# A change to a kernel

A Trainium2 kernel in raw Bass. Each change is traced through the code before it is run; then its result is given, and at the end why.

## The inputs

From the reference program:

~~~python
kernel_name = 'mk_macaron_d2_jaxref_r8_5f0de3'
~~~

The reference program's inputs, by name, type and shape:

~~~text
L0_attn_tokens: float32 [4, 512, 128]
L0_attn_norm_w: float32 [128]
L0_attn_Wq: float32 [128, 1024]
L0_attn_Wkv: float32 [128, 2048]
L0_attn_Wout: float32 [1024, 128]
L0_attn_Wg: float32 [128, 16]
L0_ffn_W1: float32 [512, 128]
L0_ffn_b1: float32 [512]
L0_ffn_W2: float32 [128, 512]
L0_ffn_b2: float32 [128]
L1_attn_ln_gamma: float32 [128]
L1_attn_ln_beta: float32 [128]
L1_attn_w_qkv: float32 [3072, 128]
L1_attn_w_out: float32 [128, 1024]
L1_attn_b_out: float32 [128]
L1_ffn_Wg: float32 [128, 8]
L1_ffn_bg: float32 [8]
L1_ffn_W1: float32 [8, 128, 512]
L1_ffn_W2: float32 [8, 512, 128]
L1_ffn_W3: float32 [8, 128, 512]
~~~

## The kernel

This version passes the check below. Parts that the changes do not touch are left out, as marked.

~~~python
import math
from contextlib import ExitStack
import concourse.bass as bass
from concourse import mybir
from concourse.bass import ds
F32 = mybir.dt.float32
F16 = mybir.dt.float16
BF16 = mybir.dt.bfloat16
I32 = mybir.dt.int32
U32 = mybir.dt.uint32
ALU = mybir.AluOpType
ACT = mybir.ActivationFunctionType
AX = mybir.AxisListType
PHASES = ("ffn", "attn0", "ffn", "moe", "attn1", "moe")
def macaron_block(nc: bass.Bass, ins, out, phases):
    tokens = ins["L0_attn_tokens"]
    NB, SEQ, D = tokens.shape
    P = 128
    TOK = NB * SEQ
    NT = TOK // P
    TPB = SEQ // P
    CH = 512
    NCH = TOK // CH
    TPC = CH // P
    INNER = ins["L0_attn_Wq"].shape[1]
    HEADS = ins["L0_attn_Wg"].shape[1]
    DH = INNER // HEADS
    PAIRS = HEADS // 2
    ITEMS = NB * PAIRS
    DFF = ins["L0_ffn_W1"].shape[0]
    FB = DFF // P
    EXPERTS, _, H = ins["L1_ffn_W1"].shape
    HB = H // P
    TOPK = 2
    ETILES = (TOPK * TOK + EXPERTS * (P - 1)) // P
    W_UP = 64.0
    LN_EPS = 1e-5
    RMS_EPS = 2.0 ** -23
    Q_UP = W_UP * DH ** -0.5
    EXP_LIFT = 4.0
    NEG = -1e30
    assert (P, CH, 2 * DH, TPC, TPB, HB) == (128, 512, 128, 4, 4, 4) and D == P
    ctx = ExitStack()
    with ctx:
        def sb(name, shape, dt):
            return ctx.enter_context(nc.sbuf_tensor(name, shape, dt))
        def sem(name):
            return ctx.enter_context(nc.semaphore(name))
        X = sb("X", [P, NT, D], F32)
        XN = sb("XN", [P, NT, D], F32)
        XTh = sb("XTh", [P, TOK], F16)
        XTl = sb("XTl", [P, TOK], F16)
        T32 = sb("T32", [P, CH], F32)
# ... lines 54 to 61 left out
        before = sb("before", [P, P], F16)
# ... lines 63 to 73 left out
        gamma = sb("gamma", [P, 1], F32)
        beta = sb("beta", [P, 1], F32)
# ... lines 76 to 78 left out
        fsm = sb("fsm", [P, 2, 4], F32)
# ... lines 80 to 109 left out
        ARENA = 22320
        GRING = 3
        XRING = 4
        YRING = 4
# ... lines 114 to 137 left out
        RING = 4
        QKh = carve([RING, 2, CH], F16)
        QKl = carve([RING, 2, CH], F16)
        VH = carve([RING, TPB, 2, DH + 2], F16)
        VL = carve([RING, TPB, 2, DH], F16)
        PCOLS = 1280
        P32 = carve([2, PCOLS], F32)
        PH = carve([2, 2, PCOLS], F16)
        PL = carve([2, 2, PCOLS], F16)
        NM = carve([2, CH], F16)
        MX = carve([TPB, 2, DH], F16)
# ... lines 149 to 153 left out
        MX_DONE = (0, 2, 6, 8)
        used[0] = 0
        used[0] = 18224
        Yt = carve([NCH, TOPK, TPC, D], F32)
# ... lines 158 to 169 left out
        XG = carve([XRING, D], F32)
# ... lines 171 to 185 left out
        SA = carve([2, H], F32)
        G32 = carve([2, H], F32)
        GH = carve([GRING, HB, P], F16)
        GL = carve([GRING, HB, P], F16)
        YS = carve([YRING, D], F32)
        ps = ctx.enter_context(nc.psum_tensor("ps", [P, 8, CH], F32))
        x_rows = nc.dram_tensor("x_rows", (TOK, D), F32).ap()
        y_rows = nc.dram_tensor("y_rows", (TOPK * TOK + ETILES * P, D), F32).ap()
# ... lines 194 to 203 left out
        s_dve_step = sem("dve_step")
# ... lines 205 to 220 left out
        s_ln_tp = sem("ln_tp")
        s_ln_hi = sem("ln_hi")
# ... lines 223 to 230 left out
        s_x_half = sem("x_half")
        s_x_moe = sem("x_moe")
# ... lines 233 to 271 left out
        s_x_rows = sem("x_rows")
# ... lines 273 to 286 left out
        s_y_got = [sem("y_got0"), sem("y_got1"), sem("y_got2"), sem("y_got3")]
        def moved(m, slot, t):
            return 16 * (m * ((ETILES + XRING - 1 - slot) // XRING) + (t + XRING - 1 - slot) // XRING)
        def stepper(eng, chain):
            n = [0]
            def step(ins):
                n[0] += 1
                ins.then_inc(chain, 1)
                eng.wait_ge(chain, n[0])
            return step
# ... lines 297 to 302 left out
        def staged(i):
            return stage[:, i // 2, (i % 2) * INNER:(i % 2 + 1) * INNER]
# ... lines 305 to 316 left out
        def quarter(q):
            i, e = q // 4, q % 4
            return stage[:, i % 2, e * H:(e + 1) * H], experts[i][1][:, e], experts[i][2][:, e]
        NORM_ORDER = ((0, 0), (0, 1), (0, 2), (0, 3), (1, 0), (1, 1), (1, 2), (1, 3), (2, 0), (3, 0), (2, 1), (3, 1),
                      (2, 2), (3, 2), (2, 3), (3, 3), (4, 0), (4, 1), (4, 2), (4, 3), (5, 0), (5, 1), (5, 2), (5, 3))
        NORM_NO = {nc_: i + 1 for i, nc_ in enumerate(NORM_ORDER)}
        TP_BANK = {(0, 0): 2, (0, 1): 3, (0, 2): 2, (0, 3): 3, (1, 0): 2, (3, 2): 2, (2, 3): 3, (3, 3): 2, (4, 0): 2,
                   (5, 3): 2}
        NORM_IN_ATTENTION = (1, 4)
        NORM_ON_DVE = ((2, 3), (3, 3), (4, 0), (5, 3))
        STATS = ({0: (1, 1), 1: (1, 2), 2: (1, 3), 11: (2, 0), 18: (3, 0), 19: (2, 1), 26: (3, 1), 27: (2, 2), 34: (3, 2),
                  35: (2, 3)},
                 {0: (4, 1), 1: (4, 2), 2: (4, 3), 11: (5, 0), 19: (5, 1), 27: (5, 2), 35: (5, 3)})
        FILL = ({0: ("down", 0, 3), 2: ("turn", 1, 1), 3: ("turn", 1, 2), 4: ("turn", 1, 3), 5: ("gate", 0, 1),
                 6: ("gate", 0, 2), 7: ("gate", 0, 3), 13: ("turn", 2, 0), 18: ("down", 1, 0), 20: ("turn", 3, 0),
                 21: ("turn", 2, 1), 26: ("down", 1, 1), 27: ("route", 0, 0), 28: ("turn", 3, 1), 29: ("turn", 2, 2),
                 34: ("down", 1, 2), 35: ("route", 0, 1)},
                {2: ("turn", 4, 1), 3: ("turn", 4, 2), 4: ("turn", 4, 3), 13: ("turn", 5, 0), 14: ("route", 1, 0),
                 21: ("turn", 5, 1), 22: ("route", 1, 1), 29: ("turn", 5, 2), 30: ("route", 1, 2)})
        for c in range(3):
            for k in range(FB):
                FILL[0][14 + 8 * c + k] = ("up", c, k)
        def fill(a, t):
            return FILL[a].get(t, (None, None, None))
        def fill_read(a, t):
            kind, n, c = fill(a, t)
            if kind == "turn":
                return s_ln_lo, NORM_NO[n, c]
            if kind == "up":
                return s_h_lo, NCH * FB + FB * n + c + 1
            if kind == "down":
                return s_x_ffn, NCH * n + c + 1
            if kind == "gate":
                return s_g_exp, c + 1
            return s_r_lg, NCH * n + c + 1
        def tp_bank(n, c):
            return TP_BANK.get((n, c), 1)
        def up_bank(f, c, k):
            if f == 0:
                return (6, 7, 0, 1)[k]
            return 4 + k if c == NCH - 1 else 1
        def dn_bank(f, c):
            return 4 + c % 2 if f == 0 else 1
        def gate_bank(c):
            return 3 if c == 0 else 1
        def route_bank(m, c):
            return 0 if c == NCH - 1 or (m, c) == (0, 2) else 1
        def quarters(t):
            return (t - 2,) if 2 <= t < 26 else ()
        def late_k(a, t):
            p, m, s, v, o = items(t)
            return p is not None and s is not None and not fill(a, t)[0]
        def hidden(f, c, k):
            u = NCH * FB * f + FB * c + k
            if f == 0:
                return u, HH_0[:, c % 2, k, :], HL_0[:, c % 2, k, :]
            return u, HH_1[:, k, :], HL_1[:, k, :]
        def halves(f, c):
            return (HH_0[:, c % 2], HL_0[:, c % 2]) if f == 0 else (HH_1, HL_1)
        LAGS = (0, 1, 2, 3, 4)
        TURNS = ITEMS + LAGS[-1]
        def items(t):
            return tuple(t - lag if 0 <= t - lag < ITEMS else None for lag in LAGS)
        def seq_of(j):
            return j // PAIRS
        def run_items(body):
            for t in range(TURNS):
                body(t)
        MAX_UNITS = (((3, 0),), ((2, 0), (0, 3 * P)), ((1, 0),))
        EXP_UNITS = (((0, 0),), ((1, 0), (3, 3 * P)), ((2, 0),))
        UNIT_AT = (0, CH, 2 * CH)
        UNIT_W = (CH, CH, 2 * P)
        KEY_AT = {k: UNIT_AT[u] + at for u, unit in enumerate(EXP_UNITS) for k, at in unit}
        TLAGS = (0, 1, 2, 3)
        OUT_LAG = 8
        def run_tiles(m, stages):
            for t in range(ETILES + TLAGS[-1]):
                for f, lag in zip(stages, TLAGS):
                    if f is not None and 0 <= t - lag < ETILES:
                        f(t - lag, ETILES * m + t - lag)
        def second_weights(i):
            bank = ps[:, 1 + i % 4, :]
            if i < 6:
                h_, l_, up = ((WQh, WQl, Q_UP), (WKh, WKl, W_UP), (WVh, WVl, W_UP))[i // 2]
                c = CH * (i % 2)
                return h_[:, c:c + CH], l_[:, c:c + CH], bank, up
            c = 4 * (i - 6)
            return WOh[:, c:c + 4], WOl[:, c:c + 4], bank.rearrange("p (c n) -> p c n", c=4), W_UP
        block = ctx.enter_context(nc.Block())
        @block.sync
        def _(sp):
            small = ((normw[:], ins["L0_attn_norm_w"].rearrange("(p a) -> p a", a=1)),
# ... lines 409 to 412 left out
                     (bgate[:], ins["L1_ffn_bg"].partition_broadcast(P)))
            sp.dma_start(f_in[:, 0], ins["L0_ffn_W1"].rearrange("(c p) d -> p c d", p=P)).then_inc(s_f_in, 16)
            sp.dma_start(f_in[:, 1], ins["L0_ffn_W2"].rearrange("p (c f) -> p c f", c=FB)).then_inc(s_f_in, 16)
            x_in = tokens.rearrange("b (t p) d -> p (b t) d", p=P)
            for c in range(1, NCH):
                sp.dma_start(X[:, TPC * c:TPC * (c + 1), :], x_in[:, TPC * c:TPC * (c + 1), :]).then_inc(s_x_in[c], 16)
            for dst, src in small:
                sp.dma_start(dst, src, allow_slow_non_contiguous=True).then_inc(s_small_in, 16)
            for i, (src, dst, _, _, _) in enumerate(heads):
                sp.dma_start(dst, src).then_inc(s_wa_in[i], 16)
            sp.dma_start(wg_in[:, 0:HEADS], ins["L0_attn_Wg"]).then_inc(s_wa_in[4], 16)
            sp.dma_start(wg_in[:, HEADS:HEADS + EXPERTS], ins["L1_ffn_Wg"]).then_inc(s_wa_in[4], 16)
            for i, (src, hi, lo) in enumerate(experts):
                if i == 0:
                    sp.wait_ge(s_wa_lo, 2)
                elif i == 1:
                    sp.wait_ge(s_lo_pool, 2)
                else:
                    sp.wait_ge(s_lo_pool, 2 + 4 * (i - 1))
                if len(src.shape) == 4:
                    dst = stage[:, i % 2, :].rearrange("p (e c d) -> p e c d", e=4, c=HB)
                else:
                    dst = stage[:, i % 2, :].rearrange("p (e h) -> p e h", e=4)
                sp.dma_start(dst, src).then_inc(s_e_in[i % 2], 16)
            sp.wait_ge(s_lo_pool, 2 + 4 * len(experts))
            flat = stage[:].rearrange("p a b -> p (a b)")
            sp.dma_start(flat[:, 0:3 * INNER].rearrange("p (c d) -> p c d", d=D), wqkv1).then_inc(s_w1_in, 16)
            sp.dma_start(flat[:, 3 * INNER:4 * INNER], wout1).then_inc(s_w1_in, 16)
            def moe(n, m):
                rows = x_rows.rearrange("(t p) d -> p t d", p=P)
                for c in range(NCH):
                    sp.wait_ge(s_ln_xn, NORM_NO[n, c])
                    sp.dma_start(rows[:, TPC * c:TPC * (c + 1), :], XN[:, TPC * c:TPC * (c + 1), :]
                                 ).then_inc(s_x_rows, 16)
                for k in range(YRING):
                    sp.wait_ge(s_y_out[k], moved(m, k, ETILES))
                for c in range(NCH):
                    for j in range(TOPK):
                        at = j * TOK + c * CH
                        sp.dma_start(Yt[:, c, j],
                                     y_rows[at:at + CH].rearrange("(t p) d -> p t d", p=P)).then_inc(s_y_got[c], 16)
            moe(3, 0)
            moe(5, 1)
            x_out = out.rearrange("b (t p) d -> p (b t) d", p=P)
            for c in range(NCH):
                sp.wait_ge(s_x_moe, TOPK * (NCH + c + 1))
                sp.dma_start(x_out[:, TPC * c:TPC * (c + 1), :], X[:, TPC * c:TPC * (c + 1), :]).then_inc(s_out_done, 16)
            sp.wait_ge(s_out_done, 16 * NCH)
        @block.gpsimd
        def _(pool):
# ... lines 463 to 472 left out
            g.memset(unit[32:33], 1.0 / W_UP).then_inc(s_b1_set, 1)
            pool.wait_ge(s_b1_set, 1)
            def rstd_of(n, c):
                pool.wait_ge(s_ln_mv, NORM_NO[n, c])
                t4 = slice(TPC * c, TPC * (c + 1))
                mean, var = mv[:, t4, 0], mv[:, t4, 1]
                twice = {1: RMS_EPS, 4: LN_EPS}.get(n)
                on_act = (n, c) not in NORM_ON_DVE
                if on_act:
                    g.tensor_scalar(pw[:, 1, t4], mean, -1.0, None, ALU.mult)
                if twice is None:
                    step(g.tensor_scalar(pw[:, 0, t4], var, LN_EPS, None, ALU.add))
                else:
                    step(g.tensor_scalar(pw[:, 0, t4], var, 1.0 + twice, LN_EPS * twice, ALU.mult, ALU.add))
                root = g.tensor_tensor(rstd[:, t4], pw[:, 0, t4], neghalf[:, t4], ALU.pow)
                if on_act:
                    step(root)
                    g.tensor_tensor(shift[:, t4], pw[:, 1, t4], rstd[:, t4], ALU.mult).then_inc(s_ln_rstd, 1)
                else:
                    root.then_inc(s_ln_rstd, 1)
            def base_add(n, c, row):
                pool.wait_ge(s_ln_xn, NORM_NO[n, c])
                xs = X[:, TPC * c:TPC * (c + 1), :]
                g.tensor_tensor(xs, xs, row.unsqueeze(1).broadcast_to([P, TPC, D]), ALU.add).then_inc(s_x_based, 1)
            def head_low(i):
                _, src, hi, lo, _ = heads[i]
                pool.wait_ge(s_e_up, i - 1)
                g.tensor_tensor(lo, src, hi, ALU.subtract).then_inc(s_lo_pool, 1)
            def quarter_low(q):
                src, hi, lo = quarter(q)
                pool.wait_ge(s_e_up, 2 + q + 1)
                g.tensor_tensor(lo, src, hi, ALU.subtract).then_inc(s_lo_pool, 1)
            def attention_set():
                g.memset(MX, 0.0)
                g.memset(VH, 1.0).then_inc(s_att_set, 1)
            def attention_masks():
                step(g.memset(sel[:], 0.0))
                step(g.memset(sel[0:1], 1.0))
                step(g.memset(sel[DH:DH + 1], 1.0))
                step(g.memset(mask_qk[:], 0.0))
                step(g.memset(mask_kq[:], 0.0))
                g.affine_select(out=mask_qk[:, CH - P:CH], in_=mask_qk[:, CH - P:CH], pattern=[[-1, P]],
                                compare_op=ALU.is_ge, fill=NEG, base=0, channel_multiplier=1)
                step(g.affine_select(out=mask_kq[:], in_=mask_kq[:], pattern=[[1, P]], compare_op=ALU.is_ge, fill=NEG,
                                     base=0, channel_multiplier=-1))
                step(g.tensor_copy(identb[:], ident[:]))
            def routing_tables():
                step(g.memset(onesh[:], 1.0))
                g.affine_select(out=before[:], in_=onesh[:], pattern=[[1, P]], compare_op=ALU.is_gt, fill=0.0,
                                base=0, channel_multiplier=-1)
                g.iota(iota_e[:], pattern=[[0, NT], [1, EXPERTS]], base=0, channel_multiplier=0,
                       allow_small_or_imprecise_dtypes=True)
                g.iota(T32[:, 0:P], pattern=[[1, P]], base=0, channel_multiplier=0, allow_small_or_imprecise_dtypes=True)
                g.iota(T32[:, P:P + NT], pattern=[[P, NT]], base=1, channel_multiplier=1,
                       allow_small_or_imprecise_dtypes=True)
                g.iota(pad_row[:], pattern=[[P, ETILES]], base=TOPK * TOK + 1, channel_multiplier=1,
                       allow_small_or_imprecise_dtypes=True)
                step(g.memset(upto[:], 1.0))
                step(g.tensor_copy(row_no[:], T32[:, 0:P]))
                step(g.tensor_copy(tile_no[:], T32[:, 0:ETILES]))
                step(g.tensor_copy(token_1[:], T32[:, P:P + NT]))
                step(g.affine_select(out=upto[:], in_=upto[:], pattern=[[1, EXPERTS], [-1, EXPERTS]],
                                     compare_op=ALU.is_ge, fill=0.0, base=0, channel_multiplier=0))
            for c in range(NCH):
                rstd_of(0, c)
            pool.wait_ge(s_small_in, 16 * 6)
            step(g.tensor_scalar(b2h[:], b2h[:], 0.5, None, ALU.mult))
            base_add(0, 0, b2h[:])
# ... lines 541 to 547 left out
            def attention(a):
                def body(t):
                    p, m, s, v, o = items(t)
                    if s is not None:
                        j = ITEMS * a + s
                        b = s & 1
                        for u in range(3):
                            cols = slice(UNIT_AT[u], UNIT_AT[u] + UNIT_W[u])
                            if u == 0:
                                pool.wait_ge(s_ph_act, j + 1)
                            else:
                                pool.wait_ge(s_ex_p, 3 * j + u + 1)
                                g.tensor_copy(PH[:, b, :, cols], P32[:, :, cols]).then_inc(s_ph_pool, 1)
                                pool.wait_ge(s_ph_pool, 2 * j + u)
                            g.tensor_tensor(PL[:, b, :, cols], P32[:, :, cols], PH[:, b, :, cols], ALU.subtract
                                            ).then_inc(s_pl, 1)
                    if a == 0 and t == 0:
                        head_low(3)
                        routing_tables()
                    if a == 0:
                        for q in quarters(t):
                            quarter_low(q)
                    if t - 2 in STATS[a]:
                        n, c = STATS[a][t - 2]
                        if n == 2:
                            base_add(n, c, b2h[:])
                        if n == 4:
                            base_add(n, c, bout[:])
                    if t in STATS[a]:
                        rstd_of(*STATS[a][t])
                run_items(body)
            def moe(m):
                pool.wait_ge(s_r_index, m + 1)
                pool.wait_ge(s_x_rows, 16 * NCH * (m + 1))
                def gather(t):
                    if t >= XRING:
                        pool.wait_ge(s_t_ps, ETILES * m + t - XRING + 1)
                    g.indirect_dma_start(XG[:, t % XRING, :], None, x_rows,
                                         bass.IndirectOffsetOnAxis(ap=row_i[:, 0, t:t + 1], axis=0)
                                         ).then_inc(s_xg_in[t % XRING], 16)
                def scatter(t):
                    pool.wait_ge(s_y_sb, ETILES * m + t + 1)
                    g.indirect_dma_start(y_rows, bass.IndirectOffsetOnAxis(ap=row_i[:, 1, t:t + 1], axis=0),
                                         YS[:, t % YRING, :], None).then_inc(s_y_out[t % YRING], 16)
                for u in range(ETILES + OUT_LAG):
                    if u < ETILES:
                        gather(u)
                    if u >= OUT_LAG:
                        scatter(u - OUT_LAG)
            attention(0)
            base_add(2, 3, b2h[:])
            rstd_of(3, 3)
            moe(0)
            rstd_of(4, 0)
            attention_set()
            base_add(4, 0, bout[:])
            attention(1)
            moe(1)
        @block.scalar
        def _(act):
            a_ = nc.scalar
            a_.dma_start(X[:, 0:TPC, :], tokens.rearrange("b (t p) d -> p (b t) d", p=P)[:, 0:TPC, :]).then_inc(s_x_in[0], 16)
            for r in (0, 32):
                a_.dma_start(T32[r:r + 1], ins["L0_ffn_b1"].rearrange("(a n) -> a n", a=1)).then_inc(s_b1_in, 16)
            def normed(n, c):
                act.wait_ge(s_ln_rstd, NORM_NO[n, c])
                for t in range(TPC * c, TPC * (c + 1)):
                    ins_ = a_.activation(XN[:, t, :], X[:, t, :], ACT.Identity, scale=rstd[:, t:t + 1],
                                         bias=shift[:, t:t + 1])
                ins_.then_inc(s_ln_xn, 1)
            def turned_x(n, c):
                act.wait_ge(s_ln_tp, NORM_NO[n, c])
                o = XTh[:, c * CH:(c + 1) * CH]
                bank = ps[:, tp_bank(n, c), :]
                if n == 1:
                    ins_ = a_.activation(o, bank, ACT.Copy, scale=normw[:])
                elif n == 4:
                    ins_ = a_.activation(o, bank, ACT.Identity, scale=gamma[:], bias=beta[:])
                else:
                    ins_ = a_.activation(o, bank, ACT.Copy)
                ins_.then_inc(s_ln_hi, 1)
            def hidden_high(f, c, k):
                u, hi, _ = hidden(f, c, k)
                act.wait_ge(s_up_ps, u + 1)
                if f == 0 and c >= 2:
                    act.wait_ge(s_dn_ps, c - 1)
                if f == 1 and c >= 1:
                    act.wait_ge(s_dn_ps, NCH + c)
                a_.activation(hi, ps[:, up_bank(f, c, k), :], ACT.Relu).then_inc(s_h_hi, 1)
            def ternary(k):
                act.wait_ge(s_f_tp, k + 1)
                a_.activation((F1, F2)[k][:].rearrange("p a b -> p (a b)"), ps[:, 1 + 3 * k, :], ACT.Copy
                              ).then_inc(s_f_got, 1)
            def gate_exp(c):
                act.wait_ge(s_g_ps, c + 1)
                a_.activation(gates[:, TPC * c:TPC * (c + 1), :].rearrange("p a b -> p (a b)"),
                              ps[:, gate_bank(c), 0:TPC * HEADS], ACT.Exp, scale=-1.0 / W_UP).then_inc(s_g_exp, 1)
            def head_high(i):
                _, src, hi, _, up = heads[i]
                act.wait_ge(s_wa_in[i], 16)
                ins_ = a_.activation(hi, src, ACT.Copy, scale=up)
                if i < 2:
                    ins_.then_inc(s_wa_hi, 1)
                else:
                    a_.activation(src, src, ACT.Copy, scale=up).then_inc(s_e_up, 1)
            def quarter_high(q):
                src, hi, _ = quarter(q)
                act.wait_ge(s_e_in[q // 4 % 2], 16 * (q // 8 + 1))
                a_.activation(hi, src, ACT.Copy, scale=W_UP)
                a_.activation(src, src, ACT.Copy, scale=W_UP).then_inc(s_e_up, 1)
            b1r = b1t[:].rearrange("p a b -> p (a b)")
            act.wait_ge(s_b1_set, 1)
# ... lines 660 to 686 left out
            act.wait_ge(s_wa_in[4], 32)
            a_.activation(WGh[:], wg_in[:, 0:HEADS], ACT.Copy, scale=W_UP).then_inc(s_wa_hi, 1)
            a_.activation(RGh[:], wg_in[:, HEADS:HEADS + EXPERTS], ACT.Copy, scale=W_UP).then_inc(s_wa_hi, 1)
            head_high(2)
            gate_exp(0)
            def attention(a):
                base = a * ITEMS
                act.wait_ge(s_att_set, a + 1)
                def body(t):
                    p, m, s, v, o = items(t)
                    def exps(u):
                        j = base + s
                        act.wait_ge(s_st_ps, 3 * j + u + 1)
                        if s >= 1:
                            act.wait_ge(s_pl, 3 * j - 3 + u + 1)
                        a_.activation(P32[:, :, UNIT_AT[u]:UNIT_AT[u] + UNIT_W[u]], ps[:, 4:6, 0:UNIT_W[u]], ACT.Exp
                                      ).then_inc(s_ex_p, 1)
                    def p_high():
                        j = base + s
                        act.wait_ge(s_ex_p, 3 * j + 1)
                        if s >= 2:
                            act.wait_ge(s_av_ps, j - 1)
                        a_.activation(PH[:, s & 1, :, 0:CH], P32[:, :, 0:CH], ACT.Copy).then_inc(s_ph_act, 1)
                    def q_high():
                        j = base + p
                        act.wait_ge(s_q_ps, j + 1)
                        if p >= RING:
                            act.wait_ge(s_st_ps, 3 * (j - RING) + 3)
                        a_.activation(QKh[:, p % RING, 0], ps[:, 0, :], ACT.Copy, scale=1.0 / W_UP).then_inc(s_q_hi, 1)
                    def k_high():
                        j = base + p
                        act.wait_ge(s_k_ps, j + 1)
                        a_.activation(QKh[:, p % RING, 1], ps[:, 1, :], ACT.Copy, scale=1.0 / W_UP).then_inc(s_k_hi, 1)
                    def turned_high():
                        j = base + o
                        act.wait_ge(s_ot_ps, j + 1)
                        if o >= 1:
                            act.wait_ge(s_op_ps, j)
                        a_.activation(OTh, ps[:, 7, :], ACT.Copy).then_inc(s_oth_sb, 1)
                    def v_high():
                        j = base + p
                        act.wait_ge(s_v_ps, j + 1)
                        if p >= RING:
                            act.wait_ge(s_av_ps, j - RING + 1)
                        a_.activation(VH[:, p % RING, :, :, 0:DH],
                                      ps[:, 0, :].rearrange("p (a b c) -> p a b c", a=TPB, b=2), ACT.Copy,
                                      scale=1.0 / W_UP).then_inc(s_v_hi, 1)
                    def minus_max():
                        j = base + m
                        act.wait_ge(s_nm_ps, j + 1)
                        if m >= 2:
                            act.wait_ge(s_st_ps, 3 * (j - 2) + 3)
                        a_.activation(NM[:, m & 1], ps[:, 2, :], ACT.Copy, scale=-1.0, bias=EXP_LIFT
                                      ).then_inc(s_nm_sb, 1)
# ... lines 741 to 768 left out
                    if a == 0 and t == 0:
                        head_high(3)
                    if a == 0:
                        for q in quarters(t):
                            quarter_high(q)
                run_items(body)
            def moe(m):
                act.wait_ge(s_r_exp, 2 * m + 1)
                a_.activation(wts[:, 1, :], wts[:, 0, :], ACT.Exp).then_inc(s_r_exp, 1)
                act.wait_ge(s_r_weight, m + 1)
                def token_high(t, w):
                    act.wait_ge(s_t_ps, w + 1)
                    if t >= 2:
                        act.wait_ge(s_b_ps, w - 1)
                    a_.activation(XTt[:, t % 2, 0], ps[:, 7 * (t % 2), 0:P], ACT.Copy).then_inc(s_t_hi, 1)
                def gate(t, w):
                    act.wait_ge(s_a_ps, w + 1)
                    if t >= 2:
                        act.wait_ge(s_g32_rdy, w - 1)
                    a_.activation(SA[:, t % 2, :], ps[:, 1, :], ACT.Silu, scale=wup[:, t:t + 1]).then_inc(s_a_sb, 1)
                def product_high(t, w):
                    act.wait_ge(s_gt_ps, w + 1)
                    if t >= GRING:
                        act.wait_ge(s_y_ps, w - GRING + 1)
                    a_.activation(GH[:, t % GRING].rearrange("p a b -> p (a b)"), ps[:, 3 + t % 2, :], ACT.Copy
                                  ).then_inc(s_g_hi, 1)
                run_tiles(m, (token_high, gate, product_high, None))
            attention(0)
            turned_x(3, 2)
            turned_x(2, 3)
            for k in range(FB):
                hidden_high(1, 3, k)
            turned_x(3, 3)
            moe(0)
            for i in range(8):
                act.wait_ge(s_w_tp, i + 1)
                hi, lo, src, up = second_weights(i)
                a_.activation(hi, src, ACT.Copy, scale=up).then_inc(s_w_hi, 1)
            turned_x(4, 0)
            attention(1)
            turned_x(5, 3)
            moe(1)
        @block.vector
        def _(dve):
            v_ = nc.vector
            step = stepper(dve, s_dve_step)
            def stats(n, c):
                if n == 0:
                    dve.wait_ge(s_x_in[c], 16)
                elif n in (1, 3):
                    dve.wait_ge(s_x_ffn, NCH * (n // 2) + c + 1)
                elif n == 4:
                    dve.wait_ge(s_x_moe, TOPK * (c + 1))
                else:
                    dve.wait_ge(s_x_att, ITEMS * (n == 5) + PAIRS * (c + 1))
                for t in range(TPC * c, TPC * (c + 1)):
                    ins_ = v_.bn_stats(bst[:, t, :], X[:, t, :])
                step(ins_)
                for t in range(TPC * c, TPC * (c + 1)):
                    ins_ = v_.bn_aggr(mv[:, t, :], bst[:, t, :])
                ins_.then_inc(s_ln_mv, 1)
            def turned_x(n, c):
                dve.wait_ge(s_ln_hi, NORM_NO[n, c])
                h = XTh[:, c * CH:(c + 1) * CH]
                l = XTl[:, c * CH:(c + 1) * CH]
                src = ps[:, tp_bank(n, c), :]
                if n == 1:
                    ins_ = v_.scalar_tensor_tensor(l, src, normw[:], h, ALU.mult, ALU.subtract)
                elif n == 4:
                    step(v_.tensor_scalar(T32[:], src, gamma[:], beta[:], ALU.mult, ALU.add))
                    ins_ = v_.tensor_tensor(l, T32[:], h, ALU.subtract)
                else:
                    ins_ = v_.tensor_tensor(l, src, h, ALU.subtract)
                ins_.then_inc(s_ln_lo, 1)
            def hidden_low(f, c, k):
                u, hi, lo = hidden(f, c, k)
                dve.wait_ge(s_h_hi, u + 1)
                v_.scalar_tensor_tensor(lo, ps[:, up_bank(f, c, k), :], 0.0, hi, ALU.max, ALU.subtract
                                        ).then_inc(s_h_lo, 1)
            def normed(n, c):
                dve.wait_ge(s_ln_rstd, NORM_NO[n, c])
                for t in range(TPC * c, TPC * (c + 1)):
                    ins_ = v_.tensor_scalar(XN[:, t, :], X[:, t, :], mv[:, t, 0:1], rstd[:, t:t + 1], ALU.subtract,
                                            ALU.mult)
                ins_.then_inc(s_ln_xn, 1)
            def x_ffn(f, c):
                dve.wait_ge(s_dn_ps, NCH * f + c + 1)
                dve.wait_ge(s_x_based, NCH * f + c + 1)
                xs = X[:, TPC * c:TPC * (c + 1), :]
                v_.scalar_tensor_tensor(xs, ps[:, dn_bank(f, c), :].rearrange("p (t d) -> p t d", t=TPC), 0.5, xs,
                                        ALU.mult, ALU.add).then_inc(s_x_ffn, 1)
            def head_low(i):
                _, src, hi, lo, up = heads[i]
                dve.wait_ge(s_wa_hi, i + 1)
                v_.scalar_tensor_tensor(lo, src, up, hi, ALU.mult, ALU.subtract).then_inc(s_wa_lo, 1)
            def gate_one(c):
                dve.wait_ge(s_g_exp, c + 1)
                gs = gates[:, TPC * c:TPC * (c + 1), :]
                v_.tensor_scalar(gs, gs, 1.0, None, ALU.add).then_inc(s_g_one, 1)
            def route(m, c):
                dve.wait_ge(s_r_ps, NCH * m + c + 1)
                lg = logits[:, TPC * c:TPC * (c + 1), :]
# ... lines 871 to 881 left out
            def ternary(k):
                step(v_.tensor_scalar(f_low[:, k], f_in[:, k], fsm[:, k, 3:4], None, ALU.is_lt))
                v_.scalar_tensor_tensor(f_in[:, k], f_in[:, k], fsm[:, k, 2:3], f_low[:, k], ALU.is_gt, ALU.subtract
                                        ).then_inc(s_f_tern, 1)
# ... lines 886 to 897 left out
            dve.wait_ge(s_b1_set, 2)
            v_.scalar_tensor_tensor(b1r[32:33], T32[32:33], W_UP, b1r[32:33], ALU.mult, ALU.subtract).then_inc(s_b1_set, 1)
            turned_x(0, 0)
            stats(0, 2)
# ... lines 902 to 920 left out
            gate_one(0)
            def x_moe(m, c):
                xs = X[:, TPC * c:TPC * (c + 1), :]
                dve.wait_ge(s_y_got[c], 16 * TOPK * (m + 1))
                for j in range(TOPK):
                    if j == 0:
                        dve.wait_ge(s_x_half, NCH * m + c + 1)
                    else:
                        dve.wait_ge(s_x_moe, TOPK * (NCH * m + c) + j)
                    v_.tensor_tensor(xs, xs, Yt[:, c, j], ALU.add).then_inc(s_x_moe, 1)
            def attention(a):
                base = a * ITEMS
                fb = 2 * ITEMS * a
                dve.wait_ge(s_att_set, a + 1)
                def body(t):
# ... lines 936 to 951 left out
                    def q_low():
                        j, r = base + p, p % RING
                        dve.wait_ge(s_q_hi, j + 1)
                        v_.scalar_tensor_tensor(QKl[:, r, 0], ps[:, 0, :], 1.0 / W_UP, QKh[:, r, 0], ALU.mult,
                                                ALU.subtract).then_inc(s_q_lo, 1)
                    def k_low():
                        j, r = base + p, p % RING
                        dve.wait_ge(s_k_hi, j + 1)
                        v_.scalar_tensor_tensor(QKl[:, r, 1], ps[:, 1, :], 1.0 / W_UP, QKh[:, r, 1], ALU.mult,
                                                ALU.subtract).then_inc(s_k_lo, 1)
                    def turned_low():
                        dve.wait_ge(s_oth_sb, base + o + 1)
                        v_.tensor_tensor(OTl, ps[:, 7, :], OTh, ALU.subtract).then_inc(s_otl_sb, 1)
                    def v_low():
                        r = p % RING
                        dve.wait_ge(s_v_hi, base + p + 1)
                        v_.scalar_tensor_tensor(VL[:, r].rearrange("p a b c -> p (a b) c"),
                                                ps[:, 0, :].rearrange("p (a c) -> p a c", a=2 * TPB), 1.0 / W_UP,
                                                VH[:, r].rearrange("p a b c -> p (a b) c")[:, :, 0:DH],
                                                ALU.mult, ALU.subtract
                                                ).then_inc(s_v_lo, 1)
# ... lines 973 to 992 left out
                    def add_out():
                        dve.wait_ge(s_op_ps, base + o + 1)
                        if o >= 1:
                            dve.wait_ge(s_x_att, base + o)
                        if a == 1 and o % PAIRS == 0:
                            dve.wait_ge(s_x_based, 2 * NCH + seq_of(o) + 1)
                        q = seq_of(o) * TPB
                        xs = X[:, q:q + TPB, :]
                        v_.scalar_tensor_tensor(xs, ps[:, 1, :].rearrange("p (t d) -> p t d", t=TPB), 1.0 / W_UP, xs,
                                                ALU.mult, ALU.add).then_inc(s_x_att, 1)
                    kind, n, c = fill(a, t)[:3]
                    if m is not None:
# ... lines 1005 to 1025 left out
                    if kind == "route":
                        route(n, c)
                    if v is not None:
                        evacuate()
                    if p is not None:
                        v_low()
                    if o is not None:
                        add_out()
                    if t in STATS[a]:
                        if STATS[a][t][0] == 4:
                            x_moe(0, STATS[a][t][1])
                        stats(*STATS[a][t])
                run_items(body)
            def moe(n, m):
                v_.tensor_tensor(wts[:, 0, :], top8[:, :, 1], top8[:, :, 0], ALU.subtract).then_inc(s_r_exp, 1)
                for j in range(TOPK):
                    ins_ = v_.tensor_copy(idxf[:, j, :], idx8[:, :, j])
                step(ins_)
                for j in range(TOPK):
                    ins_ = v_.tensor_tensor(hot[:, j], iota_e[:], idxf[:, j, :].unsqueeze(2).broadcast_to([P, NT, EXPERTS]),
                                            ALU.is_equal)
                step(ins_)
                v_.tensor_tensor(hoth, hot[:, 0], hot[:, 1], ALU.add).then_inc(s_r_hot, 1)
                dve.wait_ge(s_r_exp, 2 * m + 2)
                step(v_.tensor_scalar(wts[:, 0, :], wts[:, 1, :], 1.0, None, ALU.add))
# ... lines 1051 to 1109 left out
                def token_low(t, w):
                    dve.wait_ge(s_t_hi, w + 1)
                    v_.tensor_tensor(XTt[:, t % 2, 1], ps[:, 7 * (t % 2), 0:P], XTt[:, t % 2, 0], ALU.subtract
                                     ).then_inc(s_t_lo, 1)
                def product(t, w):
                    dve.wait_ge(s_a_sb, w + 1)
                    dve.wait_ge(s_b_ps, w + 1)
                    if t >= 2:
                        dve.wait_ge(s_gt_ps, w - 1)
                    v_.scalar_tensor_tensor(G32[:, t % 2, :], ps[:, 2, :], wup[:, t:t + 1], SA[:, t % 2, :], ALU.mult,
                                            ALU.mult).then_inc(s_g32_rdy, 1)
                def product_low(t, w):
                    g = t % GRING
                    dve.wait_ge(s_g_hi, w + 1)
                    v_.tensor_tensor(GL[:, g].rearrange("p a b -> p (a b)"), ps[:, 3 + t % 2, :],
                                     GH[:, g].rearrange("p a b -> p (a b)"), ALU.subtract).then_inc(s_g_lo, 1)
                    if t in (8, 12, 16, 20):
                        c = t // 4 - 2
                        dve.wait_ge(s_ln_xn, NORM_NO[n, c])
                        xs = X[:, TPC * c:TPC * (c + 1), :]
                        v_.scalar_tensor_tensor(xs, XN[:, TPC * c:TPC * (c + 1), :], 0.5, xs, ALU.mult, ALU.add
                                                ).then_inc(s_x_half, 1)
                def result(t, w):
                    k = t % YRING
                    dve.wait_ge(s_y_ps, w + 1)
                    if t >= YRING:
                        dve.wait_ge(s_y_out[k], moved(m, k, t))
                    v_.tensor_scalar(YS[:, k, :], ps[:, 5 + t % 2, 0:D], 0.5 / W_UP, None, ALU.mult).then_inc(s_y_sb, 1)
# ... lines 1138 to 1151 left out
            for i in range(8):
                dve.wait_ge(s_w_hi, i + 1)
                hi, lo, src, up = second_weights(i)
                v_.scalar_tensor_tensor(lo, src, up, hi, ALU.mult, ALU.subtract).then_inc(s_w_lo, 1)
            x_moe(0, 0)
            stats(4, 0)
# ... lines 1158 to 1167 left out
        def _(pe):
            mm = nc.tensor.matmul
            def turned_x(n, c):
                pe.wait_ge(s_ln_xn, NORM_NO[n, c])
                for i in range(TPC):
                    ins_ = nc.tensor.transpose(ps[:, tp_bank(n, c), i * P:(i + 1) * P], XN[:, TPC * c + i, :], ident[:])
                ins_.then_inc(s_ln_tp, 1)
            def split_mm(dst, sh, sl, mh, ml, inc=None):
                mm(dst, sh, mh, start=True, stop=False)
                mm(dst, sh, ml, start=False, stop=False)
                ins_ = mm(dst, sl, mh, start=False, stop=True)
                if inc is not None:
                    ins_.then_inc(inc, 1)
                return ins_
            def up(f, c, k):
                u, bank = NCH * FB * f + FB * c + k, up_bank(f, c, k)
                pe.wait_ge(s_ln_lo, NORM_NO[2 * f, c])
                if f == 0 and u >= 4:
                    pe.wait_ge(s_h_lo, u - 3)
                mm(ps[:, bank, :].rearrange("p (a b) -> p a b", a=TPC), b1t[:, k, :],
                   unit[:].unsqueeze(1).broadcast_to([P, TPC, P]), start=True, stop=False)
                mm(ps[:, bank, :], F1[:, k, :], XTh[:, c * CH:(c + 1) * CH], start=False, stop=False)
                mm(ps[:, bank, :], F1[:, k, :], XTl[:, c * CH:(c + 1) * CH], start=False, stop=True).then_inc(s_up_ps, 1)
            def down(f, c):
                pe.wait_ge(s_h_lo, NCH * FB * f + FB * (c + 1))
                if f == 0 and c >= 2:
                    pe.wait_ge(s_x_ffn, c - 1)
                hi, lo = halves(f, c)
                for i in range(TPC):
                    for k in range(FB):
                        for part in (hi, lo):
                            ins_ = mm(ps[:, dn_bank(f, c), i * D:(i + 1) * D], part[:, k, i * P:(i + 1) * P],
                                      F2[:, k, :], start=(k == 0 and part is hi), stop=(k == FB - 1 and part is lo))
                ins_.then_inc(s_dn_ps, 1)
            def gate(c):
                pe.wait_ge(s_ln_lo, NORM_NO[1, c])
                for i in range(TPC):
                    tok = slice((TPC * c + i) * P, (TPC * c + i + 1) * P)
                    split_mm(ps[:, gate_bank(c), i * HEADS:(i + 1) * HEADS], XTh[:, tok], XTl[:, tok], WGh[:], WGl[:],
                             s_g_ps if i == TPC - 1 else None)
            def route(m, c):
                pe.wait_ge(s_ln_lo, NORM_NO[3 + 2 * m, c])
                for t in range(TPC * c, TPC * (c + 1)):
                    tok = slice(t * P, (t + 1) * P)
                    split_mm(ps[:, route_bank(m, c), t * EXPERTS:(t + 1) * EXPERTS], XTh[:, tok], XTl[:, tok], RGh[:],
                             RGl[:], s_r_ps if t == TPC * c + TPC - 1 else None)
# ... lines 1214 to 1218 left out
            def ternary(k):
                pe.wait_ge(s_f_tern, k + 1)
                for c in range(FB):
                    ins_ = nc.tensor.transpose(ps[:, 1 + 3 * k, c * P:(c + 1) * P], f_in[:, k, c, :], ident[:])
                ins_.then_inc(s_f_tp, 1)
# ... lines 1224 to 1264 left out
                    def project_k():
                        if p > LAGS[-1]:
                            pe.wait_ge(s_x_att, base + p - LAGS[-1])
                        elif fill(a, t - 1)[0]:
                            pe.wait_ge(*fill_read(a, t - 1))
                        hp = slice((p % PAIRS) * P, (p % PAIRS + 1) * P)
                        seq = slice(seq_of(p) * SEQ, (seq_of(p) + 1) * SEQ)
                        split_mm(ps[:, 1, :], WKh[:, hp], WKl[:, hp], XTh[:, seq], XTl[:, seq], s_k_ps)
                    def project_v():
                        pe.wait_ge(s_q_lo, base + p + 1)
                        if p == 0 and a == 0:
                            pe.wait_ge(s_lo_pool, 1)
                        hp = slice((p % PAIRS) * P, (p % PAIRS + 1) * P)
                        for i in range(TPB):
                            k = seq_of(p) * SEQ + i * P
                            tok = slice(k, k + P)
                            split_mm(ps[:, 0, i * P:(i + 1) * P], XTh[:, tok], XTl[:, tok], WVh[:, hp], WVl[:, hp],
                                     s_v_ps if i == TPB - 1 else None)
# ... lines 1283 to 1316 left out
                    def max_rows():
                        pe.wait_ge(s_mx_red, 8 * (base + m) + 8)
                        for i in range(TPB):
                            ins_ = mm(ps[:, 2, i * P:(i + 1) * P], MX[:, i].rearrange("p x d -> p (x d)"), identh[:],
                                      start=True, stop=True)
                        ins_.then_inc(s_nm_ps, 1)
# ... lines 1323 to 1343 left out
                    def score_masks(u):
                        for n_, (k, at) in enumerate(EXP_UNITS[u]):
                            for x in range(2):
                                ins_ = mm(ps[:, 4 + x, at:at + P], identb[:], mask_kq[:], start=False,
                                          stop=(n_ == len(EXP_UNITS[u]) - 1))
                        ins_.then_inc(s_st_ps, 1)
# ... lines 1350 to 1368 left out
                    def turn_outputs():
                        pe.wait_ge(s_o_ev, base + o + 1)
                        for i in range(TPB):
                            ins_ = nc.tensor.transpose(ps[:, 7, i * P:(i + 1) * P],
                                                       O32[:, i].rearrange("p x d -> p (x d)"), ident[:])
                        ins_.then_inc(s_ot_ps, 1)
# ... lines 1375 to 1446 left out
                def load_offsets(t):
                    _, at = nc.values_load_multi_w_load_instructions(
                        tile_ei[0:1, t:min(t + 8, ETILES)], engines=(mybir.EngineType.PE,), min_val=0,
                        max_val=(EXPERTS - 1) * H,
                        skip_runtime_bounds_check_because="VectorE clamps the expert to the last one before it scales")
                    offsets.extend(at)
                load_offsets(0)
                def turned_token(t, w):
                    pe.wait_ge(s_xg_in[t % XRING], moved(m, t % XRING, t + 1))
                    if t >= 2:
                        pe.wait_ge(s_t_lo, w - 1)
                    nc.tensor.transpose(ps[:, 7 * (t % 2), 0:P], XG[:, t % XRING, :], ident[:]).then_inc(s_t_ps, 1)
# ... lines 1459 to 1471 left out
                def turned_product(t, w):
                    k = t % 2
                    pe.wait_ge(s_g32_rdy, w + 1)
                    if t >= 2:
                        pe.wait_ge(s_g_lo, w - 1)
                    for f in range(HB):
                        ins_ = nc.tensor.transpose(ps[:, 3 + k, f * P:(f + 1) * P], G32[:, k, f * P:(f + 1) * P], ident[:])
                    ins_.then_inc(s_gt_ps, 1)
# ... lines 1480 to 1522 left out
def kernel(**inputs):
# ... lines 1524 to 1529 left out
    for name, a in inputs.items():
        a = _np.ascontiguousarray(a)
        arrays[f"in_{name}"] = a
        args[name] = nc.dram_tensor(f"in_{name}", a.shape, _mybir.dt.from_np(a.dtype), kind="ExternalInput").ap()
    shape = inputs["L0_attn_tokens"].shape
    out = nc.dram_tensor("out_x", shape, _mybir.dt.float32, kind="ExternalOutput").ap()
# ... lines 1536 to 1538 left out
~~~

## The check

Each version is built for the chip and then run in the instruction-level simulator with its race detector on. The run must end, and the outputs must be finite and agree with the reference within bounds. A version can fail by a data race, a semaphore race, a deadlock, NaN or inf, wrong values, a read of memory that it has not written, or a refusal by the build. The simulator fills memory that was never written with NaN and refuses most reads of bytes that still belong to an earlier tile. The race detector takes semaphore waits and drains, with what follows from them, as order. Queue order serves between TensorE's matmuls and transposes, except in the row-tile case below; on another engine it does not order a compute instruction's write after an earlier compute instruction's read, whatever the distance. It also counts as data races, when nothing orders them, two engines on one PSUM bank and 32-partition quadrant, reads included; two matmuls from different row tiles of one tiling mode into one bank and quadrant; and two Pool instructions in which different Q7 cores both read or both write the same 16 partitions, the cores being counted from each operand's start partition. A wait on an engine's compute instruction covers its earlier compute instructions. Most reads of SBUF or PSUM bytes last written under another tensor's name are refused, padding included.

## Change 1, to the kernel above

~~~diff
--- before.py
+++ after.py
@@ -324,14 +324,14 @@
                    (5, 3): 2}
         NORM_IN_ATTENTION = (1, 4)
         NORM_ON_DVE = ((2, 3), (3, 3), (4, 0), (5, 3))
-        STATS = ({0: (1, 1), 1: (1, 2), 2: (1, 3), 11: (2, 0), 18: (3, 0), 19: (2, 1), 26: (3, 1), 27: (2, 2), 34: (3, 2),
+        STATS = ({3: (1, 1), 6: (1, 2), 8: (1, 3), 11: (2, 0), 18: (3, 0), 19: (2, 1), 26: (3, 1), 27: (2, 2), 34: (3, 2),
                   35: (2, 3)},
-                 {0: (4, 1), 1: (4, 2), 2: (4, 3), 11: (5, 0), 19: (5, 1), 27: (5, 2), 35: (5, 3)})
-        FILL = ({0: ("down", 0, 3), 2: ("turn", 1, 1), 3: ("turn", 1, 2), 4: ("turn", 1, 3), 5: ("gate", 0, 1),
-                 6: ("gate", 0, 2), 7: ("gate", 0, 3), 13: ("turn", 2, 0), 18: ("down", 1, 0), 20: ("turn", 3, 0),
+                 {3: (4, 1), 6: (4, 2), 8: (4, 3), 11: (5, 0), 19: (5, 1), 27: (5, 2), 35: (5, 3)})
+        FILL = ({0: ("down", 0, 3), 5: ("turn", 1, 1), 6: ("gate", 0, 1), 8: ("turn", 1, 2), 9: ("gate", 0, 2),
+                 10: ("turn", 1, 3), 11: ("gate", 0, 3), 13: ("turn", 2, 0), 18: ("down", 1, 0), 20: ("turn", 3, 0),
                  21: ("turn", 2, 1), 26: ("down", 1, 1), 27: ("route", 0, 0), 28: ("turn", 3, 1), 29: ("turn", 2, 2),
                  34: ("down", 1, 2), 35: ("route", 0, 1)},
-                {2: ("turn", 4, 1), 3: ("turn", 4, 2), 4: ("turn", 4, 3), 13: ("turn", 5, 0), 14: ("route", 1, 0),
+                {5: ("turn", 4, 1), 8: ("turn", 4, 2), 10: ("turn", 4, 3), 13: ("turn", 5, 0), 14: ("route", 1, 0),
                  21: ("turn", 5, 1), 22: ("route", 1, 1), 29: ("turn", 5, 2), 30: ("route", 1, 2)})
         for c in range(3):
             for k in range(FB):
@@ -439,18 +439,17 @@
             sp.dma_start(flat[:, 0:3 * INNER].rearrange("p (c d) -> p c d", d=D), wqkv1).then_inc(s_w1_in, 16)
             sp.dma_start(flat[:, 3 * INNER:4 * INNER], wout1).then_inc(s_w1_in, 16)
             def moe(n, m):
-                rows = x_rows.rearrange("(t p) d -> p t d", p=P)
                 for c in range(NCH):
                     sp.wait_ge(s_ln_xn, NORM_NO[n, c])
-                    sp.dma_start(rows[:, TPC * c:TPC * (c + 1), :], XN[:, TPC * c:TPC * (c + 1), :]
-                                 ).then_inc(s_x_rows, 16)
+                    sp.dma_start(x_rows[c * CH:(c + 1) * CH].rearrange("(p t) d -> p t d", t=TPC),
+                                 XN[:, TPC * c:TPC * (c + 1), :]).then_inc(s_x_rows, 16)
                 for k in range(YRING):
                     sp.wait_ge(s_y_out[k], moved(m, k, ETILES))
                 for c in range(NCH):
                     for j in range(TOPK):
                         at = j * TOK + c * CH
                         sp.dma_start(Yt[:, c, j],
-                                     y_rows[at:at + CH].rearrange("(t p) d -> p t d", p=P)).then_inc(s_y_got[c], 16)
+                                     y_rows[at:at + CH].rearrange("(p t) d -> p t d", t=TPC)).then_inc(s_y_got[c], 16)
             moe(3, 0)
             moe(5, 1)
             x_out = out.rearrange("b (t p) d -> p (b t) d", p=P)
@@ -502,6 +501,13 @@
                 src, hi, lo = quarter(q)
                 pool.wait_ge(s_e_up, 2 + q + 1)
                 g.tensor_tensor(lo, src, hi, ALU.subtract).then_inc(s_lo_pool, 1)
+            def x_moe(c):
+                pool.wait_ge(s_y_got[c], 16 * TOPK)
+                pool.wait_ge(s_x_half, c + 1)
+                for j in range(TOPK):
+                    pool.wait_ge(s_x_moe, TOPK * c + j)
+                    xs = X[:, TPC * c:TPC * (c + 1), :]
+                    g.tensor_tensor(xs, xs, Yt[:, c, j], ALU.add).then_inc(s_x_moe, 1)
             def attention_set():
                 g.memset(MX, 0.0)
                 g.memset(VH, 1.0).then_inc(s_att_set, 1)
@@ -523,7 +529,7 @@
                 g.iota(iota_e[:], pattern=[[0, NT], [1, EXPERTS]], base=0, channel_multiplier=0,
                        allow_small_or_imprecise_dtypes=True)
                 g.iota(T32[:, 0:P], pattern=[[1, P]], base=0, channel_multiplier=0, allow_small_or_imprecise_dtypes=True)
-                g.iota(T32[:, P:P + NT], pattern=[[P, NT]], base=1, channel_multiplier=1,
+                g.iota(T32[:, P:P + NT], pattern=[[CH, NCH], [1, TPC]], base=1, channel_multiplier=TPC,
                        allow_small_or_imprecise_dtypes=True)
                 g.iota(pad_row[:], pattern=[[P, ETILES]], base=TOPK * TOK + 1, channel_multiplier=1,
                        allow_small_or_imprecise_dtypes=True)
@@ -564,6 +570,8 @@
                     if a == 0 and t == 0:
                         head_low(3)
                         routing_tables()
+                    if a == 1 and t < NCH - 1:
+                        x_moe(t + 1)
                     if a == 0:
                         for q in quarters(t):
                             quarter_low(q)
@@ -598,8 +606,8 @@
             base_add(2, 3, b2h[:])
             rstd_of(3, 3)
             moe(0)
+            attention_set()
             rstd_of(4, 0)
-            attention_set()
             base_add(4, 0, bout[:])
             attention(1)
             moe(1)
@@ -775,6 +783,7 @@
             def moe(m):
                 act.wait_ge(s_r_exp, 2 * m + 1)
                 a_.activation(wts[:, 1, :], wts[:, 0, :], ACT.Exp).then_inc(s_r_exp, 1)
+                a_.activation(fsm[:, 1, 0:1], fsm[:, 0, 0:1], ACT.Silu)
                 act.wait_ge(s_r_weight, m + 1)
                 def token_high(t, w):
                     act.wait_ge(s_t_ps, w + 1)
@@ -804,6 +813,7 @@
                 act.wait_ge(s_w_tp, i + 1)
                 hi, lo, src, up = second_weights(i)
                 a_.activation(hi, src, ACT.Copy, scale=up).then_inc(s_w_hi, 1)
+            a_.activation(fsm[:, 1, 0:1], fsm[:, 0, 1:2], ACT.Exp)
             turned_x(4, 0)
             attention(1)
             turned_x(5, 3)
@@ -828,14 +838,16 @@
                     ins_ = v_.bn_aggr(mv[:, t, :], bst[:, t, :])
                 ins_.then_inc(s_ln_mv, 1)
             def turned_x(n, c):
-                dve.wait_ge(s_ln_hi, NORM_NO[n, c])
                 h = XTh[:, c * CH:(c + 1) * CH]
                 l = XTl[:, c * CH:(c + 1) * CH]
                 src = ps[:, tp_bank(n, c), :]
+                if n == 4:
+                    dve.wait_ge(s_ln_tp, NORM_NO[n, c])
+                    step(v_.tensor_scalar(T32[:], src, gamma[:], beta[:], ALU.mult, ALU.add))
+                dve.wait_ge(s_ln_hi, NORM_NO[n, c])
                 if n == 1:
                     ins_ = v_.scalar_tensor_tensor(l, src, normw[:], h, ALU.mult, ALU.subtract)
                 elif n == 4:
-                    step(v_.tensor_scalar(T32[:], src, gamma[:], beta[:], ALU.mult, ALU.add))
                     ins_ = v_.tensor_tensor(l, T32[:], h, ALU.subtract)
                 else:
                     ins_ = v_.tensor_tensor(l, src, h, ALU.subtract)
@@ -1032,8 +1044,6 @@
                     if o is not None:
                         add_out()
                     if t in STATS[a]:
-                        if STATS[a][t][0] == 4:
-                            x_moe(0, STATS[a][t][1])
                         stats(*STATS[a][t])
                 run_items(body)
             def moe(n, m):
~~~

### Trace

1. Hunks in order.
- STATS and FILL: turns of chunks 1 to 3 of norms 1 and 4 move to steps 5, 8, 10; their stats to 3, 6, 8; gates to 6, 9, 11. PSUM bank 1 and X, XN are touched.
- SP moe: x_rows and the y_rows reads use row order (p t) inside a chunk.
- Pool gains x_moe(c), touching X, Yt, s_y_got, s_x_half, s_x_moe; it is called in attention(1) at t = 0, 1, 2.
- The token_1 iota pattern becomes [[CH, NCH], [1, TPC]] with multiplier TPC.
- attention_set() moves ahead of rstd_of(4, 0).
- ACT gains two one-column activations on fsm (Silu, Exp).
- DVE turned_x for n == 4: the T32 tensor_scalar now follows a wait on s_ln_tp, with the s_ln_hi wait after it.
- DVE attention loses its x_moe(0, c) calls.

2. Schedule. PAIRS is not printed as a number; FILL's table reaches 35 as its last step and seq_of changes each quarter of ITEMS, consistent with ITEMS = 32 and PAIRS = 8. Does chunk 1's XTl arrive before item p = 8 at t = 8? The turn is at t = 5, so yes. Chunk 2 turns at 8 for p = 16, chunk 3 at 10 for p = 24. NORM_ORDER still lists (1,1), (1,2), (1,3), then (2,0) at step 11, so the counting semaphores keep their order. Pool rstd_of follows STATS at 3, 6, 8 and base_add(4, c) at 5, 8, 10. add_out needs s_x_based = 2*NCH+2 at o = 8, t = 12, which is later than 5. The normed and fill calls inside the bodies are left out; no cycle shows in what is printed.

3. Row order. Is the permutation consistent? XN[p, 4c+i] goes to row 512c + 4p + i. The iota at column 4c+i gives 1 + 512c + i + 4p, the same row plus one. The Yt read takes y_rows[j*TOK + 512c + 4p + i] into [p, i]. For p = 127, c = 3, i = 3 the row is 1536 + 508 + 3 = 2047, the last one. These mappings agree. The destination has 16 columns and the pattern counts 4*4 = 16. The values stay small integers, exact in fp32.

4. Pool x_moe. Chunk 1: waits s_y_got[1] >= 32, s_x_half >= 2, s_x_moe >= 2. DVE's x_moe(0, 0) supplies increments 1 and 2 before its attention(1). Pool then adds at values 2 and 3, each addition waiting for the previous one. Chunk 3 finishes at 8. DVE stats(4, 1) waits for s_x_moe >= 4, so it sees Pool's sum. Does Pool ever wait on DVE's later work here? Only on s_x_half and DVE's first pair, both earlier. The next increments come from moe(1), where x_moe(1, 0) waits for TOPK*NCH for its second add and for s_x_half before the first; norm 5 work, which follows all norm 4 stats, precedes that. Operands are SBUF only, so they are legal on Pool. This closes.

5. Earlier attention_set. The old rstd_of(4, 0) waited for s_ln_mv, which follows stats(4, 0), x_moe(0, 0) and s_y_got[0], hence the full scatter counts awaited by SP. Now the memsets of MX and VH follow the last scatter's issue; Pool has waited s_y_sb for the last tile only. In-flight scatter DMAs still read YS. Do MX or VH share bytes with YS? The carve bases between lines 158 and 185 are left out, so the overlap cannot be settled. The last PE and DVE tile work is covered by the s_y_sb wait. This stays a possible race only.

6. Dummy activations. ACT writes fsm[:, 1, 0:1] and reads fsm[:, 0, 0:1] and fsm[:, 0, 1:2]. The writers of fsm are in left-out lines, and the ternary phase that uses columns 2 and 3 ends before ACT gets F1, F2 through s_f_tp. The written column is a dead statistic by then, as far as the printed lines show. The results are not read.

7. DVE turned_x for n == 4. Who else reads the bank? PE increments s_ln_tp after the four transposes into ps[:, tp_bank(n, c)]. ACT's turned_x does `act.wait_ge(s_ln_tp, NORM_NO[n, c])` and then reads `bank = ps[:, tp_bank(n, c), :]` with the Identity activation, incrementing s_ln_hi. Previously DVE waited for s_ln_hi first, so its PSUM read came after ACT's. Now DVE does `dve.wait_ge(s_ln_tp, NORM_NO[n, c])` and at once reads `src = ps[:, tp_bank(n, c), :]` in the tensor_scalar.

8. Does something else order the pair? Take (4, 0): NORM_NO = 17, bank 2, 128 partitions, 512 columns. ACT reaches it after the eight s_w_tp waits and the Exp. DVE reaches it after the s_w_lo loop, x_moe and stats(4, 0). ACT does not wait on any DVE increment issued after the tensor_scalar, and DVE's s_ln_hi wait comes only behind it, after step(). So both reads start from the same s_ln_tp value with no edge in either direction. The last s_w_hi wait covers only ACT instructions before turned_x. For (4, 1) at t = 5 the bank is 1 and the turned_x functions are the same.

9. Does read against read matter? The Trainium skill's PSUM page says two engines on one bank and quadrant at once raise PSUM_COLLISION, ScalarE read with VectorE read included, and that the readers then get wrong data. The check counts it too. All four quadrants are shared here. T32 itself is safe: step waits for its write before the subtract.

10. Weighing. The bank conflict of step 8 holds on every schedule, since no semaphore relates the two reads. The attention_set overlap of step 5 is only possible and is of the same class. Row order, semaphore counts and the Pool additions close. The forecast is a data race on PSUM bank 2 between ACT's and DVE's reads in turned_x(4, 0).

Verdict before the run: it fails with a data race (chance of passing: 3 in 100).

### Result

The version failed with a data race.

~~~text
PsumBankConflict: PSUM bank conflict (core 0): Activation READ(ps) and the earlier DVE READ(ps) both use PSUM bank 2, partitions 0-31, and nothing orders them: the earlier instruction is DVE instruction #1248 and engine Activation is only synchronized with DVE instructions through #1247.
Prior Instruction I-6564 : DVE TensorScalarPtr wait:S[ln_tp]>=17 out=[dt.float32@T32_set:[[512, 128], [1, 512]]] in=[dt.float32@ps_set+1024:[[4096, 128], [1, 512]], dt.float32@gamma_set:[[1, 128], [1, 1]], dt.float32@beta_set:[[1, 128], [1, 1]]] op0=AluOpType.mult reverse0=False op1=AluOpType.add reverse1=False apply_transpose=False is_tensor_scalar_addr=False is_scalar_tensor_tensor=False is_tensor_tensor_scan=False negate_second_output=False  update:S[dve_step]++1
Current Instruction I-3177 : ACT Activation wait:S[ln_tp]>=17 out=[dt.float16@XTh_set:[[2048, 128], [1, 512]]] in=[dt.float32@ps_set+1024:[[4096, 128], [1, 512]], dt.float32@beta_set:[[1, 128], [1, 1]], dt.float32@gamma_set:[[1, 128], [1, 1]], 0] func=ActivationFunctionType.Identity  update:S[ln_hi]++1
~~~

## Trying a fix

Steps 7 and 8 found it. DVE #1248 (I-6564) and ACT's I-3177 both wait only `S[ln_tp]>=17`, NORM_NO of (4, 0), before reading bank 2. The DVE read again needs `s_ln_hi`, which ACT's read increments; T32 is untouched.

~~~diff
--- before.py
+++ after.py
@@ -843,5 +843,5 @@
                 src = ps[:, tp_bank(n, c), :]
                 if n == 4:
-                    dve.wait_ge(s_ln_tp, NORM_NO[n, c])
+                    dve.wait_ge(s_ln_hi, NORM_NO[n, c])
                     step(v_.tensor_scalar(T32[:], src, gamma[:], beta[:], ALU.mult, ALU.add))
                 dve.wait_ge(s_ln_hi, NORM_NO[n, c])
~~~

ACT's read now completes before DVE's for every norm 4 chunk, in banks 2 and 1 alike. The second `s_ln_hi` wait is already met and harmless. ACT's read needs nothing from the later DVE work, so no cycle arises. The early memsets of `attention_set` likely ran before the reported conflict without a message. The remaining risk is attention(1): Pool's `x_moe` and the moved fills, whose left-out callers were not reached. They appear consistent, so passing is likely. Chance of passing: 87 in 100.

The patched version passed the check.

The pass confirms the order between the two reads and ended attention(1) without a message; the patched version was not run on a chip. It cures the fault. It gives up that hunk's early start of the `T32` product before `s_ln_hi`, and leaves a second, redundant `s_ln_hi` wait for n == 4. The forecast on the early memsets and the fills rested partly on left-out lines.

## Why change 1 failed

The deciding rule is that two engines may not use one PSUM bank and quadrant unordered, reads included; the check counts it and the Trainium skill's PSUM page states it. Before the change, the `s_ln_hi` wait at the top of DVE's `turned_x` kept its read behind ACT's.

On a chip, that page's measured ScalarE-read with VectorE-read collisions mostly returned wrong data. Whether these two reads overlap in time there is not run.

The trace in hindsight. Steps 7 and 8 decided it, and step 9 gave the rule. Step 4 is false in "waits for TOPK*NCH for its second add": `TOPK * (NCH * m + c) + j` with m = 1, c = 0, j = 1 is 9, not 8; its conclusion stands. Step 5 is false in "waited s_y_sb for the last tile only": `scatter` waits `ETILES * m + t + 1` for every tile. Step 5's possible overlap of YS with MX or VH rested on left-out carve lines. The patched version keeps that early `attention_set()` and passed, so the checker found no race there; the chip is not run. Steps 2 and 6 leaned partly on left-out lines.

To carry over. When a wait on one reader's completion is replaced by a wait on the common producer, check whether the two readers are on different engines and share a PSUM bank and quadrant, because read against read must be ordered there as well.
